# A change to a kernel

A Trainium2 kernel in raw Bass. Each change is traced through the code before it is run; then its result is given, and at the end why.

## The reference

~~~python
import numpy as np
import jax
import jax.numpy as jnp
def _softmax(x, axis=-1):
    return jax.nn.softmax(x, axis=axis)
def _gelu(x):
    return jax.nn.gelu(x, approximate=True)
def _silu(x):
    return jax.nn.silu(x)
def _sigmoid(x):
    return jax.nn.sigmoid(x)
def _layernorm(x, axis=-1, eps=1e-05):
    m = jnp.mean(x, axis=axis, keepdims=True)
    v = jnp.var(x, axis=axis, keepdims=True)
    return (x - m) / jnp.sqrt(v + eps)
def _scatter_add(tgt, idx, src, axis=0):
    return tgt.at[idx].add(src)
def _segment_sum(src, seg, n):
    return jax.ops.segment_sum(src, seg, n)
kernel_name = 'mk_flamingo_gated_d1_seqx_r4_69797d'
def setup_inputs(seed: int=0):
    np.random.seed(seed)
    _w = jnp.asarray
    def _rec_inputs():
        import jax
        import jax.numpy as jnp
        _rk = jax.random.key(seed)
        x = 7.22e-05 + 1 * jax.random.normal(jax.random.fold_in(_rk, 1), (1, 2048, 256), jnp.float32)
        _lenS = 2048 - jax.random.randint(jax.random.fold_in(_rk, 7), (1,), 0, max(1, 2048 // 4) + 1, jnp.int32)
        _lenS2 = 1601 - jax.random.randint(jax.random.fold_in(_rk, 8), (1,), 0, max(1, 1601 // 4) + 1, jnp.int32)
        _ctx_1024P = jax.random.normal(jax.random.fold_in(_rk, 11), (1, 16, 256), jnp.float32)
        _ctx_1024c = jax.random.dirichlet(jax.random.fold_in(_rk, 511), 0.3 * jnp.ones((16,), jnp.float32), (1, 1601))
        _ctx_1024t = jnp.einsum('bsk,bkd->bsd', _ctx_1024c, _ctx_1024P)
        _ctx_1024t = _ctx_1024t * jax.lax.rsqrt(jnp.mean(jnp.square(_ctx_1024t)) + 1e-12) * 0.953939
        ctx_1024 = 4.13588e-05 + 0.999923 * (_ctx_1024t + 0.3 * jax.random.normal(jax.random.fold_in(_rk, 611), (1, 1601, 256), jnp.float32))
        _g = jax.random.normal(jax.random.fold_in(_rk, 9001), (2, 1), jnp.float32)
        _g = jnp.sign(_g) * jnp.maximum(jnp.abs(_g), 1.0) + (_g == 0) * 1.0
        g_xattn = _g[0]
        g_ffn = _g[1]
        return (x, ctx_1024, g_xattn, g_ffn)
    x, ctx_1024, g_xattn, g_ffn = _rec_inputs()
    def _L0_xattn_setup():
        import jax, jax.numpy as jnp
        import numpy as np
        KDIM = 64
        key = jax.random.key(seed)
        ks = jax.random.split(key, 7)
        B, S, M, H, D = (4, 512, 256, 16, 64)
        q = jax.random.normal(ks[0], (B, S, M), dtype=jnp.float32)
        k = jax.random.normal(ks[1], (B, S, M), dtype=jnp.float32)
        v = jax.random.normal(ks[2], (B, S, M), dtype=jnp.float32)
        sc = 1.0 / np.sqrt(M)
        Wq = jax.random.normal(ks[3], (H, M, D), dtype=jnp.float32) * sc
        Wk = jax.random.normal(ks[4], (H, M, D), dtype=jnp.float32) * sc
        Wv = jax.random.normal(ks[5], (H, M, D), dtype=jnp.float32) * sc
        Wo = jax.random.normal(ks[6], (H * D, M), dtype=jnp.float32) * (1.0 / np.sqrt(H * D))
        return {'q': q, 'k': k, 'v': v, 'Wq': Wq, 'Wk': Wk, 'Wv': Wv, 'Wo': Wo}
    _L0_xattn_all = _L0_xattn_setup()
    _L0_xattn_in = {k: v for k, v in _L0_xattn_all.items() if k in ('Wq', 'Wk', 'Wv', 'Wo')}
    del _L0_xattn_all
    def _L0_ffn_setup():
        import jax, jax.numpy as jnp
        import numpy as np
        BLOCK = 32
        W_BITS = 4
        ACT_BITS = 16
        def act_qdq(x):
            qmax = 2.0 ** (ACT_BITS - 1) - 1.0
            scale = jnp.maximum(jnp.max(jnp.abs(x)) / qmax, 1e-12)
            return jnp.clip(jnp.round(x / scale), -qmax - 1.0, qmax) * scale
        def fixed_qdq_u16(x):
            scale = 1.0 / 65536.0
            return jnp.clip(jnp.round(x / scale), 0.0, 65535.0) * scale
        def lpbq_dequant(w):
            O, I = w.shape
            qmax = 2.0 ** (W_BITS - 1) - 1.0
            wb = w.reshape(O, I // BLOCK, BLOCK)
            s = jnp.maximum(jnp.max(jnp.abs(wb), axis=-1, keepdims=True) / qmax, 1e-12)
            wq = jnp.clip(jnp.round(wb / s), -qmax - 1.0, qmax) * s
            return wq.reshape(O, I)
        key = jax.random.key(seed)
        k1, k2, k3, k4 = jax.random.split(key, 4)
        B, S, H, I = (2, 1024, 256, 768)
        x = jax.random.normal(k1, (B, S, H), jnp.float32)
        w_gate = jax.random.normal(k2, (I, H), jnp.float32) * 0.02
        w_up = jax.random.normal(k3, (I, H), jnp.float32) * 0.02
        w_down = jax.random.normal(k4, (H, I), jnp.float32) * 0.02
        return {'x': x, 'w_gate': w_gate, 'w_up': w_up, 'w_down': w_down}
    _L0_ffn_all = _L0_ffn_setup()
    _L0_ffn_in = {k: v for k, v in _L0_ffn_all.items() if k in ('w_gate', 'w_up', 'w_down')}
    del _L0_ffn_all
    return {'x': x, 'ctx_1024': ctx_1024, 'g_xattn': g_xattn, 'g_ffn': g_ffn, 'L0_xattn_Wq': _L0_xattn_in['Wq'], 'L0_xattn_Wk': _L0_xattn_in['Wk'], 'L0_xattn_Wv': _L0_xattn_in['Wv'], 'L0_xattn_Wo': _L0_xattn_in['Wo'], 'L0_ffn_w_gate': _L0_ffn_in['w_gate'], 'L0_ffn_w_up': _L0_ffn_in['w_up'], 'L0_ffn_w_down': _L0_ffn_in['w_down']}
def reference(x, ctx_1024, g_xattn, g_ffn, L0_xattn_Wq, L0_xattn_Wk, L0_xattn_Wv, L0_xattn_Wo, L0_ffn_w_gate, L0_ffn_w_up, L0_ffn_w_down):
    import jax
    import jax.numpy as jnp
    def _L0_xattn_ref(q, k, v, Wq, Wk, Wv, Wo):
        import jax, jax.numpy as jnp
        import numpy as np
        KDIM = 64
        Q = jnp.einsum('bsm,hmd->bhsd', q, Wq)
        K = jnp.einsum('bsm,hmd->bhsd', k, Wk)
        V = jnp.einsum('bsm,hmd->bhsd', v, Wv)
        scores = jnp.einsum('bhsd,bhtd->bhst', Q, K) / jnp.sqrt(jnp.asarray(KDIM, Q.dtype))
        A = jax.nn.softmax(scores, axis=-1)
        O = jnp.einsum('bhst,bhtd->bhsd', A, V)
        B, H, S, D = O.shape
        Ocat = jnp.transpose(O, (0, 2, 1, 3)).reshape(B, S, H * D)
        return Ocat @ Wo
    def _L0_ffn_ref(x, w_gate, w_up, w_down):
        import jax, jax.numpy as jnp
        import numpy as np
        BLOCK = 32
        W_BITS = 4
        ACT_BITS = 16
        def act_qdq(x):
            qmax = 2.0 ** (ACT_BITS - 1) - 1.0
            scale = jnp.maximum(jnp.max(jnp.abs(x)) / qmax, 1e-12)
            return jnp.clip(jnp.round(x / scale), -qmax - 1.0, qmax) * scale
        def fixed_qdq_u16(x):
            scale = 1.0 / 65536.0
            return jnp.clip(jnp.round(x / scale), 0.0, 65535.0) * scale
        def lpbq_dequant(w):
            O, I = w.shape
            qmax = 2.0 ** (W_BITS - 1) - 1.0
            wb = w.reshape(O, I // BLOCK, BLOCK)
            s = jnp.maximum(jnp.max(jnp.abs(wb), axis=-1, keepdims=True) / qmax, 1e-12)
            wq = jnp.clip(jnp.round(wb / s), -qmax - 1.0, qmax) * s
            return wq.reshape(O, I)
        x = act_qdq(x)
        up = act_qdq(x @ lpbq_dequant(w_up).T)
        gate = act_qdq(x @ lpbq_dequant(w_gate).T)
        sig = fixed_qdq_u16(jax.nn.sigmoid(gate))
        gate = act_qdq(gate * sig)
        o = act_qdq(gate * up)
        return o @ lpbq_dequant(w_down).T
    x = x + jnp.tanh(g_xattn[0]) * _L0_xattn_ref(_layernorm(x, axis=-1), ctx_1024, ctx_1024, L0_xattn_Wq, L0_xattn_Wk, L0_xattn_Wv, L0_xattn_Wo)
    x = x + jnp.tanh(g_ffn[0]) * _L0_ffn_ref(_layernorm(x, axis=-1), L0_ffn_w_gate, L0_ffn_w_up, L0_ffn_w_down)
    return x
_drawn_inputs = setup_inputs
def setup_inputs(seed=0):
    import zlib
    import numpy as np
    out = dict(_drawn_inputs(seed))
    spreads = {}
    factors = {}
    for name, (base, spread) in spreads.items():
        noise = np.random.default_rng([zlib.crc32(name.encode()), seed]).standard_normal(out[name].shape)
        drawn = base * np.exp(spread * noise) if base else spread * noise
        out[name] = jnp.asarray(drawn.astype(out[name].dtype))
    for name, factor in factors.items():
        out[name] = (out[name] * factor).astype(out[name].dtype)
    return out
~~~

## The kernel

This version passes the check below. Parts that the changes do not touch are left out, as marked.

~~~python
import concourse.bass as bass
from concourse import mybir
from contextlib import ExitStack
import numpy as np
F32 = mybir.dt.float32
F32R = mybir.dt.float32r
I16 = mybir.dt.int16
I32 = mybir.dt.int32
ALU = mybir.AluOpType
ACT = mybir.ActivationFunctionType
AX = mybir.AxisListType
S = 2048
T = 1601
M = 256
H = 16
D = 64
F = 768
BLOCK = 32
P = 128
KT = M // P
FT = F // P
PAIRS = H // 2
CHUNK = 512
CHUNKS = S // CHUNK
TOK = S // P
TT = -(-T // P)
TLAST = T - (TT - 1) * P
TE = T + 1
STEPS = CHUNKS * TT
HALF = 400
MPIECES = [(0, HALF), (HALF, HALF), (2 * HALF, HALF + 2), (TE - HALF - 2, HALF + 2)]
UNITS = (TOK // CHUNKS) * len(MPIECES)
RING = 4
SCALE = float(D) ** -0.5
EPS = 1e-5
ROUND = 1.5 * 2.0 ** 23
QMAX = 2.0 ** 15 - 1
WMAX = 2.0 ** 3 - 1
TINY = 1e-12
SIG = 65536.0
N_TURNED = 24
ACT_TURNED = [0, 2, 4, 6, 8]
DVE_TURNED = [n for n in range(N_TURNED) if n not in ACT_TURNED]
N_WT = 8
N_DN = 3
W_STEPS = 12
WEIGHTS_AT = [i for i in range(1, STEPS) if i % TT not in (2, 9)][:2 * W_STEPS]
TURNED_AT = [39, 40, 46, 47, 48, 49, 50, 51]
LAYERNORM_AT = [36, 37, 40, 44, 48, 50]
ACT_ROUNDS = [0, 1, 3, 4]
POOL_TILES = [1, 3]
DVE_UP = [0, 2, 4]
DVE_TILES = [it for it in range(FT) if it not in POOL_TILES]
X, GATE, UP, GS, OUT = range(5)
OUT3 = ["D3'", "Oa3'", "Ob3'"]
PREP = [f"{k}{n}" for k in "KQV" for n in range(4)]
BEFORE_M = ["K0", "K1", "K2", "K3", "Q0"]
WITHIN_M = {2: "Q1", 5: "V0", 8: "V1", 11: "V2", 14: "V3"}
PROLOGUE = BEFORE_M + [WITHIN_M[n] for n in sorted(WITHIN_M)] + ["T0"]
D_AT, OA_AT, OB_AT, T_AT, PREP_AT = 2, 5, 6, 11, (7, 9, 12)
FULL = {}
for _c in range(CHUNKS):
    _d = "3'" if _c == 0 else str(_c - 1)
    FULL.update({TT * _c + _i: _n for _i, _n in (
        (D_AT, "D" + _d), (OA_AT, "Oa" + _d), (OB_AT, "Ob" + _d), (T_AT, f"T{(_c + 1) % CHUNKS}"),
        *((PREP_AT[_k], PREP[3 * _c + _k]) for _k in range(3)))})
FIRST = {i: n for i, n in FULL.items() if n != "Ob3'"}
FIRST.update(dict(zip(sorted((D_AT, PREP_AT[0], OA_AT)), ("Q2+", "Q3+", "K0"))))
LAST = {i: n for i, n in FULL.items() if n not in PREP + ["T0"]}
LAST.update({i: f"W{n}" for n, i in enumerate(TURNED_AT)})
assert len(LAST) == 4 * CHUNKS - 1 + N_WT
UNITS_AT = [1, 2, 1, 1, 1, 1, 2, 1, 1, 2, 1, 1, 1]
LEAD = 2
EARLY = sum(UNITS_AT[-LEAD:])
QUARTERS = {3: (0, 1), 4: (2, 3)}
def desk_order(first=False, last=False):
    return FIRST if first else LAST if last else FULL
def desk_before(p, name):
    def at(order):
        return [order[i] for i in sorted(order)].index(name)
    if isinstance(p, int) and p == -1:
        return PROLOGUE.index(name)
    if isinstance(p, int) and p == 0:
        return len(PROLOGUE) + at(FIRST)
    ahead = len(PROLOGUE) + len(FIRST) - len(FULL)
    if isinstance(p, int) and p == PAIRS:
        return ahead + len(FULL) * (PAIRS - 1) + len(LAST) + OUT3.index(name)
    return p * len(FULL) + (ahead + at(LAST if isinstance(p, int) and p == PAIRS - 1 else FULL))
def prepared(p, name, b):
    return (p, 1 - b) if name.endswith("+") else (p + 1, b)
def units_at(i, last=False):
    c, t = i // TT, i % TT
    table = UNITS_AT
    if t < TT - LEAD:
        chunk, done = c + 1, EARLY + sum(table[:t])
    else:
        chunk, done = c + 2, sum(table[TT - LEAD:t])
    if last and chunk >= CHUNKS:
        return [], chunk
    return list(range(done, done + table[t])), chunk
def ug_made(it):
    return 2 * (it + 1) - sum(1 for t in DVE_UP if t <= it)
assert sum(UNITS_AT) == UNITS
def gated_block(nc, x, ctx, g_xattn, g_ffn, wq, wk, wv, wo, w_gate, w_up, w_down, out):
    whole = ExitStack()
    with whole:
        def sem(name):
            return whole.enter_context(nc.semaphore(name))
        def keep(name, shape, dt=F32):
            return whole.enter_context(nc.sbuf_tensor(name, shape, dt))
        xacc = keep("xacc", [P, TOK, M])
        ident = keep("ident", [P, P])
        ones = keep("ones", [P, D])
        gates = keep("gates", [P, 2])
        tg = keep("tg", [P, 2])
        st = keep("st", [P, TOK, 6])
        mv = keep("mv", [P, TOK, 2])
        sd = keep("sd", [P, TOK])
        rs = keep("rs", [P, TOK])
        epst = keep("epst", [P, 1])
        ones1 = keep("ones1", [1, P])
        hi_x = keep("hi_x", [P, TOK])
        lo_x = keep("lo_x", [P, TOK])
        rsi = keep("rsi", [P, TOK])
        tgs = keep("tgs", [P, 1])
        lanes = keep("lanes", [P, 5, 6])
        part = keep("part", [P, 5])
        big = keep("big", [1, 5])
        unit = keep("unit", [1, 5])
        raw = keep("raw", [1, 5])
        inv = keep("inv", [1, 5])
# ... lines 132 to 136 left out
        def sb(name, shape, dt=F32):
            return att.enter_context(nc.sbuf_tensor(name, shape, dt))
        def pair_buffers(b):
            q_hi.append(sb(f"q_hi{b}", [P, S], F32R))
            q_lo.append(sb(f"q_lo{b}", [P, S], F32R))
            k_hi.append(sb(f"k_hi{b}", [P, TE], F32R))
            k_lo.append(sb(f"k_lo{b}", [P, TE], F32R))
            v_pair.append(sb(f"v_pair{b}", [P, TT, P]))
        q_hi, q_lo, k_hi, k_lo, v_pair = [], [], [], [], []
        pair_buffers(0)
        xnT = sb("xnT", [P, KT, S])
        ctxT = sb("ctxT", [P, KT, TE])
        pair_buffers(1)
        ctx_nat = [v_pair[b][:, :, :] for b in range(2)]
        psum_p = sb("psum_p", [P, 2, 2 * CHUNK])
        o_sb = sb("o_sb", [P, 2, CHUNK])
# ... lines 153 to 155 left out
        w_o = sb("w_o", [P, M])
        mx = sb("mx", [P, 2, TOK // CHUNKS, len(MPIECES)])
        nm = sb("nm", [P, 2 * TOK // CHUNKS])
        nmT = sb("nmT", [2 * TOK // CHUNKS, P], F32R)
        att.close()
        ffn = ExitStack()
        def sf(name, shape, dt=F32):
            return ffn.enter_context(nc.sbuf_tensor(name, shape, dt))
        def one_after_the_other(first, *then):
            with ExitStack() as scope:
                buffer = scope.enter_context(nc.sbuf_tensor(*first))
            others = [sf(*t) for t in then]
            size = [sum(4 // (2 if dt == I16 else 1) * int(np.prod(shape[1:])) for _, shape, dt in ts)
                    for ts in ((first,), then)]
            if size[0] > size[1]:
                sf(first[0] + "_rest", [P, (size[0] - size[1]) // 4])
            return buffer, others
        w_nat, (xq_lo,) = one_after_the_other(("w_nat", [P, 2 * FT, M], F32), ("xq_lo", [P, KT, S], F32R))
# ... lines 174 to 189 left out
        sc = [whole.enter_context(nc.psum_tensor(f"scores{b}", [P, 2 * CHUNK], F32)) for b in range(2)]
        mb = whole.enter_context(nc.psum_tensor("mb", [P, 2 * CHUNK], F32))
        ob = whole.enter_context(nc.psum_tensor("ob", [P, CHUNK], F32))
        desk = whole.enter_context(nc.psum_tensor("desk", [P, CHUNK], F32))
# ... lines 194 to 203 left out
        took_act, took_dve = sem("took_act"), sem("took_dve")
        desk_full, desk_free = sem("desk_full"), sem("desk_free")
        hi_ready, zeroed = sem("hi_ready"), sem("zeroed")
        max_full, max_free, nm_ready = sem("max_full"), sem("max_free"), sem("nm_ready")
# ... lines 208 to 228 left out
        def turned_from(n):
            if n < 8:
                kt, c = n // 4, n % 4
                tiles = range(4 * c, min(4 * c + 4, TT))
                return [(ctx_nat[kt][0:key_tile(t), t, :], key_tile(t)) for t in tiles], ctx_in[kt], 32
            if n < 24:
                kt, c = n % 2, n % 8 // 2
                src = [((xn if n < 16 else xn2)[:, 4 * c + j, kt * P:(kt + 1) * P], P) for j in range(4)]
                return (src, xn_ready, 4 * c + 4) if n < 16 else (src, xq_ready, c + 1)
        def weights_from(n):
            if n < 8:
                base, kt, g = n // 4 * FT, n % 4 // 2, n % 2
                return [w_nat[:, base + 3 * g + j, kt * P:(kt + 1) * P] for j in range(3)], W_STEPS * (n // 4 + 1)
            outs = wd_nat[:, :, :].rearrange("p (o a) m -> p o (a m)", o=M // P)
            return [outs[:, o, k * P:(k + 1) * P]
                    for k in (2 * (n - N_WT), 2 * (n - N_WT) + 1) for o in range(M // P)], 3 * W_STEPS
        def turned_to(n):
            kt, c = (n // 4, n % 4) if n < 8 else (n % 2, n % 8 // 2)
            dst = ctxT if n < 8 else xnT if n < 16 else xq_hi
            if n < 8 and c == 3:
                return ctxT[:, kt, c * CHUNK:T], TLAST, ctxT[:, kt, T:TE]
            return dst[:, kt, c * CHUNK:(c + 1) * CHUNK], CHUNK
        def weights_to(n):
            if n < N_WT:
                return w_hi[:, n // 4, n % 4 // 2, 3 * P * (n % 2):3 * P * (n % 2 + 1)], 3 * P
            return w_dn[:, 2 * (n - N_WT):2 * (n - N_WT) + 2, :].rearrange("p a m -> p (a m)"), CHUNK
        def prologue_bank(name):
            n = PROLOGUE.index(name)
            return mb[:, (n - 2) * CHUNK:(n - 1) * CHUNK] if n in (2, 3) else (desk, ob)[n % 2][:, :]
        def result(j):
            return (quad + [mb[:, 0:CHUNK], mb[:, CHUNK:], ob[:, :], desk[:, :]])[j % 8][:, 0:M]
        def key_tile(t):
            return TLAST if t == TT - 1 else P
        def k_cols(c):
            return c * CHUNK, min(CHUNK, TE - c * CHUNK)
        block = whole.enter_context(nc.Block())
        @block.sync
        def _(sp):
            for b in range(KT):
                sp.dma_start(ctx_nat[b][:, 0:TT - 1, :],
                             ctx[0, 0:(TT - 1) * P, b * P:(b + 1) * P].rearrange("(j p) m -> p j m", p=P))\
                  .then_inc(ctx_in[b], 16)
                sp.dma_start(ctx_nat[b][0:TLAST, TT - 1, :], ctx[0, (TT - 1) * P:T, b * P:(b + 1) * P])\
                  .then_inc(ctx_in[b], 16)
            def load(k, q):
                n = "qkv".index(k)
                for h in range(2):
                    sp.dma_start(w_qkv[n][:, :, h * D:(h + 1) * D], (wq_v, wk_v, wv_v)[n][q, :, :, h, :])\
                      .then_inc((wq_in, wk_in, wv_in)[n], 16)
            def send_shift(p, c):
                sp.wait_ge(desk_free, desk_before(p, f"T{c}") + 1)
                for h in range(2):
                    sp.dma_start(shift[h * D:h * D + 1, c % 2, :].bitcast(F32),
                                 nmT[4 * h:4 * h + 4, :].bitcast(F32)).then_inc(shift_in, 16)
            def window(p, b, first=False, last=False):
                if not last:
                    order = desk_order(first, last)
                    sp.wait_ge(desk_full, desk_before(p, order[min(order)]))
                    load("k", p + 1)
                    load("v", p + 1)
                    if first:
                        sp.wait_ge(desk_full, desk_before(p, "Q3+") + 1)
                    load("q", p + 1)
                else:
                    sp.wait_ge(pv_done, p * STEPS)
                    sp.dma_start(w_nat[:, 0:FT, :], w_gate.rearrange("(j p) m -> p j m", p=P)).then_inc(wf_in[0], 16)
                    sp.dma_start(w_nat[:, FT:2 * FT, :], w_up.rearrange("(j p) m -> p j m", p=P)).then_inc(wf_in[1], 16)
                if not first:
                    sp.wait_ge(desk_full, desk_before(p, "Ob3'") + 1)
                    sp.dma_start(w_o[:, :], wo_v[p]).then_inc(wo_in, 16)
                for c in range(1, CHUNKS):
                    send_shift(p, c)
                if not last:
                    send_shift(p, 0)
            load("k", 0)
            for c in range(4):
                sp.dma_start(xacc[:, 4 * c:4 * c + 4, :], x_v[:, 4 * c:4 * c + 4, :]).then_inc(x_in[c], 16)
            for k in "qv":
                load(k, 0)
            sp.dma_start(gates[:, 0:1], g_xattn.unsqueeze(0).broadcast_to([P, 1])).then_inc(g_in, 16)
            sp.dma_start(gates[:, 1:2], g_ffn.unsqueeze(0).broadcast_to([P, 1])).then_inc(g_in, 16)
            sp.dma_start(w_o[:, :], wo_v[0]).then_inc(wo_in, 16)
            sp.wait_ge(zeroed, 4)
            send_shift(-1, 0)
            window(0, 0, first=True)
            with sp.Fori(0, PAIRS // 2 - 1) as n:
                window(1 + 2 * n, 1)
                window(2 + 2 * n, 0)
            window(PAIRS - 1, 1, last=True)
            sp.wait_ge(desk_full, desk_before(PAIRS, "Ob3'") + 1)
            sp.dma_start(wd_nat[:, :, :].rearrange("p (o a) m -> p o (a m)", o=M // P),
                         w_down.rearrange("(o p) m -> p o m", p=P)).then_inc(wf_in[2], 16)
            for c in range(4):
                sp.wait_ge(dn_free, 4 * c + 4)
                sp.dma_start(out_v[:, 4 * c:4 * c + 4, :], xacc[:, 4 * c:4 * c + 4, :]).then_inc(y_out, 16)
            sp.wait_ge(y_out, 64)
        @block.gpsimd
        def _(pool):
# ... lines 327 to 340 left out
            def add(p, i):
                c, t, rows = i // TT, i % TT, key_tile(i % TT)
                if t == 0:
                    return
                acc = psum_p[0:rows, c % 2, :]
                pool.wait_ge(exp_done, p * STEPS + (i + 1))
                if t == 1:
                    if not (isinstance(p, int) and p == 0 and c < 2):
                        before = (p - 1, "D2") if c == 0 else (p, "D3'" if c == 1 else f"D{c - 2}")
                        pool.wait_ge(desk_full, desk_before(*before) + 1)
                    nc.gpsimd.tensor_tensor(acc, ring[:, (i - 1) % RING, :], ring[:, i % RING, :],
                                            ALU.add).then_inc(added, 2)
# ... lines 353 to 355 left out
            def window(p):
                for i in range(STEPS):
                    add(p, i)
# ... lines 359 to 362 left out
            window(PAIRS - 1)
            for c in range(CHUNKS):
                xc = xn2[:, 4 * c:4 * c + 4, :]
                pool.wait_ge(x_cen, 4 * c + 4)
# ... lines 367 to 371 left out
                pool.wait_ge(ug_int, ug_made(it))
                nc.gpsimd.tensor_scalar(up[:, it, :], int_a[it % 2], 1.0, 0.0, ALU.mult, ALU.add).then_inc(o_pool, 1)
                nc.gpsimd.tensor_scalar(gate[:, it, :], int_b[it % 2], 1.0, 0.0, ALU.mult, ALU.add).then_inc(o_pool, 1)
                pool.wait_ge(o_pool, 3 * n + 2)
                nc.gpsimd.tensor_tensor(gate[:, it, :], gate[:, it, :], up[:, it, :], ALU.mult).then_inc(o_pool, 1)
        @block.scalar
        def _(act):
            def take_turned(n, dst, cols, extra=None):
                act.wait_ge(turned, n + 1)
                last = nc.scalar.activation(dst, quad[n % 4][:, 0:cols], ACT.Copy)
                if extra is not None:
                    last = nc.scalar.activation(extra, quad[n % 4][:, cols - 1:cols], ACT.Copy)
                last.then_inc(took_act, 1)
            def desk_piece(p, name, b):
                k = name[0]
                n = int(name[1]) if k in "QKVT" else 0
                prologue = isinstance(p, int) and p == -1
                bank = prologue_bank(name) if prologue else desk
                if k in "QK":
                    _, to = prepared(p, name, b)
                    c0, w = (n * CHUNK, CHUNK) if k == "Q" else k_cols(n)
                    act.wait_ge(desk_full, desk_before(p, name) + 1)
                    nc.scalar.activation((q_hi if k == "Q" else k_hi)[to][:, c0:c0 + w], bank[:, 0:w], ACT.Copy)\
                      .then_inc(hi_ready, 1)
                if k == "W":
                    dst, w = weights_to(int(name[1:]))
                    act.wait_ge(desk_full, desk_before(p, name) + 1)
                    nc.scalar.activation(dst, desk[:, 0:w], ACT.Copy)\
                       .then_inc(w_split, 1)
                if k == "V":
                    act.wait_ge(desk_full, desk_before(p, name) + 1)
                    if n < 3:
                        nc.scalar.activation(v_pair[b][:, 4 * n:4 * n + 4, :],
                                             bank[:, :].rearrange("p (a d) -> p a d", d=P), ACT.Copy)\
                          .then_inc(desk_free, 1)
                    else:
                        nc.scalar.activation(v_pair[b][0:TLAST, TT - 1, :], bank[0:TLAST, 0:P], ACT.Copy)\
                          .then_inc(desk_free, 1)
                if k == "T":
                    act.wait_ge(desk_full, desk_before(p, name) + 1)
                    if not (isinstance(p, int) and p == -1):
                        act.wait_ge(shift_in, p * (32 * CHUNKS) + 32 * (n or CHUNKS))
                    nc.scalar.activation(nmT[:, :], bank[0:2 * TOK // CHUNKS, 0:P], ACT.Copy).then_inc(desk_free, 1)
            act.wait_ge(consts, 1)
            nc.scalar.activation(sd[:, 0:1], epst[:, :], ACT.Sqrt).then_inc(table_in, 1)
            for n in range(0, 8, 2):
                take_turned(n, *turned_to(n))
            for name in PROLOGUE:
                if name == "K2":
                    act.wait_ge(stats, TOK)
                    act.wait_ge(table_in, 1)
                    nc.scalar.activation(sd[:, :], mv[:, :, 1], ACT.Sqrt, bias=epst[:, :]).then_inc(sd_ready, 1)
                    act.wait_ge(g_in, 32)
                    nc.scalar.activation(tg[:, :], gates[:, :], ACT.Tanh).then_inc(tg_ready, 1)
                if name == "Q0":
                    take_turned(8, *turned_to(8))
                desk_piece(-1, name, 0)
            def exp(p, i):
                rows = key_tile(i % TT)
                act.wait_ge(sc_full, p * STEPS + (i + 1))
                if not (isinstance(p, int) and p == 0 and i < RING):
                    act.wait_ge(pv_done, p * STEPS + (i - RING + 1))
                    act.wait_ge(added, p * STEPS + (i - RING + 1))
                nc.scalar.activation(ring[0:rows, i % RING, :], sc[i % 2][0:rows, :], ACT.Exp, scale=SCALE)\
                  .then_inc(exp_done, 1)
            def copy_o(p, c):
                act.wait_ge(pv_done, p * STEPS + TT * (c + 1))
                if c < 2:
                    if not (isinstance(p, int) and p == 0):
                        act.wait_ge(desk_full, desk_before(p - 1, "Ob2") + 1 if c == 0 else desk_before(p, "Ob3'") + 1)
                else:
                    act.wait_ge(desk_full, desk_before(p, f"Ob{c - 2}") + 1)
                nc.scalar.activation(o_sb[:, c % 2, :], ob[:, :], ACT.Copy).then_inc(o_copied, 1)
            def window(p, b, first=False, last=False):
                for i in range(STEPS):
                    exp(p, i)
                    name = desk_order(first, last).get(i)
                    if name:
                        desk_piece(p, name, 1 - b)
                    if i and i % TT == 0:
                        copy_o(p, i // TT - 1)
                copy_o(p, CHUNKS - 1)
            window(0, 0, first=True)
            with act.Fori(0, PAIRS // 2 - 1) as n:
                window(1 + 2 * n, 1)
# ... lines 457 to 460 left out
            for n in range(16, N_TURNED):
                dst, cols = turned_to(n)
                act.wait_ge(turned, n + 1)
                nc.scalar.activation(dst, quad[n % 4], ACT.Copy, bias=-ROUND).then_inc(x_split, 1)
            def take_product(n):
                dst, m = (gate, n) if n < 4 * FT else (up, n - 4 * FT)
                act.wait_ge(fg_full, n + 1)
                nc.scalar.activation(dst[:, m // 4, m % 4 * CHUNK:(m % 4 + 1) * CHUNK], quad[n % 4], ACT.Copy)\
                   .then_inc(fg_free, 1)
            for n in range(4 * FT + 4):
# ... lines 471 to 474 left out
            for it in range(FT):
                if it:
                    for c in range(4):
                        take_product(4 * FT + 4 * it + c)
                    if it >= FT - N_DN:
                        dst, w = weights_to(N_WT + it - (FT - N_DN))
                        act.wait_ge(wd_full, it - (FT - N_DN) + 1)
                        nc.scalar.activation(dst, desk[:, 0:w], ACT.Copy).then_inc(wd_free, 1)
                if it >= 2:
                    act.wait_ge(gs_ready, it - 1)
                if it:
                    nc.scalar.activation(int_a[it % 2], gate[:, it, :], ACT.Copy, scale=scb[:, GATE, 1:2])\
                       .then_inc(g_int, 1)
                    act.wait_ge(g_int, it)
# ... lines 489 to 493 left out
            for it in range(FT):
# ... lines 495 to 498 left out
                if it not in DVE_UP:
                    nc.scalar.activation(int_a[it % 2], up[:, it, :], ACT.Copy, scale=scb[:, UP, 1:2])\
                      .then_inc(ug_int, 1)
                nc.scalar.activation(int_b[it % 2], gate[:, it, :], ACT.Copy, scale=scb[:, GS, 1:2]).then_inc(ug_int, 1)
            act.wait_ge(gm_ready, 4)
            for it in ACT_ROUNDS:
                nc.scalar.activation(gate[:, it, :], gate[:, it, :], ACT.Copy, bias=ROUND,
                                     scale=scb[:, OUT, 1:2]).then_inc(o_rnd, 1)
        @block.vector
        def _(dve):
            def layernorm_stats(tiles, base):
                for j in tiles:
                    if base == 0 and j % 4 == 0:
                        dve.wait_ge(x_in[j // 4], 16)
                    nc.vector.bn_stats(st[:, j, :], xacc[:, j, :]).then_inc(ln_stats, 1)
                for j in tiles:
                    dve.wait_ge(ln_stats, base + j + 1)
                    nc.vector.bn_aggr(mv[:, j, :], st[:, j, :]).then_inc(stats, 1)
            def take_turned(n, dst, cols, extra=None):
                dve.wait_ge(turned, n + 1)
                last = nc.vector.tensor_copy(dst, quad[n % 4][:, 0:cols])
                if extra is not None:
                    last = nc.vector.tensor_copy(extra, quad[n % 4][:, cols - 1:cols])
                last.then_inc(took_dve, 1)
            def unit_max(g, n, deep):
                bank = mpair[(g * UNITS + n) % 3] if deep else mpair[0]
                j, u = n // 4, n % 4
                if n == 0 and not (isinstance(g, int) and g == 0):
                    dve.wait_ge(nm_ready, g)
                dve.wait_ge(max_full, g * UNITS + (n + 1))
                nc.vector.tensor_reduce(mx[:, :, j, u], bank[:, :, 0:MPIECES[u][1]], AX.X, ALU.max)\
                  .then_inc(max_free, 1)
                if n == UNITS - 1:
                    dve.wait_ge(max_free, g * UNITS + UNITS)
                    nc.vector.tensor_reduce(nm[:, :], mx[:, :, :, :].rearrange("p h j u -> p (h j) u"), AX.X,
                                            ALU.max, negate=True).then_inc(nm_ready, 1)
            def desk_piece(p, name, b):
                k = name[0]
                if k in "QK":
                    q, to = prepared(p, name, b)
                    n = int(name[1])
                    c0, w = (n * CHUNK, CHUNK) if k == "Q" else k_cols(n)
                    bank = prologue_bank(name) if isinstance(p, int) and p == -1 else desk
                    hi, lo = (q_hi, q_lo) if k == "Q" else (k_hi, k_lo)
                    dve.wait_ge(hi_ready, q * 8 + (PREP.index(name[:2]) + 1))
                    nc.vector.tensor_tensor(lo[to][:, c0:c0 + w], bank[:, 0:w], hi[to][:, c0:c0 + w].bitcast(F32),
                                            ALU.subtract).then_inc(desk_free, 1)
                if k == "O":
                    c, u = int(name[2]), "ab".index(name[1])
                    dve.wait_ge(desk_full, desk_before(p, name) + 1)
                    dst = xacc[:, 4 * c + 2 * u:4 * c + 2 * u + 2, :]
                    nc.vector.scalar_tensor_tensor(out=dst, in0=desk[:, :].rearrange("p (a m) -> p a m", m=M),
                                                   scalar=tg[:, 0:1], in1=dst, op0=ALU.mult, op1=ALU.add)\
                      .then_inc(desk_free, 1)
                if k == "W":
                    n = int(name[1:])
                    hi, w = weights_to(n)
                    lo = w_lo[:, n // 4, n % 4 // 2, 3 * P * (n % 2):3 * P * (n % 2 + 1)]
                    dve.wait_ge(w_split, n + 1)
                    nc.vector.tensor_tensor(lo, desk[:, 0:w], hi.bitcast(F32), ALU.subtract).then_inc(desk_free, 1)
            def normalise(done, q, p, name):
                cols = slice(q * P, (q + 1) * P)
                if q == 0:
                    dve.wait_ge(desk_full, desk_before(p, name) + 1)
                    dve.wait_ge(o_copied, done + 1)
                nc.vector.reciprocal(desk[:, cols], desk[:, cols]).then_inc(den_inv, 1)
                dve.wait_ge(den_inv, done * 4 + (q + 1))
                o = o_sb[:, int(name[1]) % 2, cols]
                op = nc.vector.tensor_tensor(o, o, desk[:, cols], ALU.mult)
                if q == 3:
                    op.then_inc(desk_free, 1)
            def quantise_weights(step):
                n, k, half = step // W_STEPS, step % W_STEPS // 2, step % 2
                each = FT * M // BLOCK // 2
                blocks = slice((2 * n + half) * each, (2 * n + half + 1) * each)
                first = half * FT // 2 + (n * FT if n < 2 else 0)
                wb = (w_nat if n < 2 else wd_nat)[:, first:first + FT // 2, :].rearrange("p a (k i) -> p (a k) i", i=BLOCK)
                if k == 0:
                    dve.wait_ge(wf_in[n], 16)
                    op = nc.vector.tensor_reduce(wmax[:, blocks], wb, AX.X, ALU.max, apply_absolute_value=True)
                else:
                    dve.wait_ge(w_step, step - 1)
                if k == 1:
                    op = nc.vector.tensor_scalar(wsc[:, blocks], wmax[:, blocks], 1.0 / WMAX, TINY, ALU.mult, ALU.max)
                if k == 2:
                    op = nc.vector.reciprocal(winv[:, blocks], wsc[:, blocks])
                if k == 3:
                    op = nc.vector.tensor_tensor(wb, wb, winv[:, blocks].unsqueeze(2).broadcast_to([P, each, BLOCK]),
                                                 ALU.mult)
                if k == 4:
                    op = nc.vector.tensor_scalar(wb, wb, ROUND, ROUND, ALU.add, ALU.subtract)
                if k == 5:
                    op = nc.vector.tensor_tensor(wb, wb, wsc[:, blocks].unsqueeze(2).broadcast_to([P, each, BLOCK]),
                                                 ALU.mult)
                op.then_inc(w_step, 1)
            def second_layernorm(tiles, p, name):
                dve.wait_ge(desk_free, desk_before(p, name) + 1)
                layernorm_stats(tiles, TOK)
                tiles = slice(tiles[0], tiles[-1] + 1)
                nc.vector.tensor_reduce(hi_x[:, tiles], xacc[:, tiles, :], AX.X, ALU.max).then_inc(x_range, 1)
                nc.vector.tensor_reduce(lo_x[:, tiles], xacc[:, tiles, :], AX.X, ALU.min).then_inc(x_range, 1)
            for n in range(1, 8, 2):
                take_turned(n, *turned_to(n))
            layernorm_stats(range(TOK), 0)
            for name in ("K0", "K1"):
                desk_piece(-1, name, 0)
            dve.wait_ge(sd_ready, 1)
            nc.vector.reciprocal(rs[:, :], sd[:, :]).then_inc(rs_ready, 1)
            dve.wait_ge(rs_ready, 1)
            for j in range(TOK):
                nc.vector.tensor_scalar(xn[:, j, :], xacc[:, j, :], mv[:, j, 0:1], rs[:, j:j + 1],
                                        ALU.subtract, ALU.mult).then_inc(xn_ready, 1)
                if j == 7:
                    take_turned(9, *turned_to(9))
            for name in ("K2", "K3"):
                desk_piece(-1, name, 0)
            for n in range(10, 14):
                take_turned(n, *turned_to(n))
            desk_piece(-1, "Q0", 0)
            for n in range(14, 16):
                take_turned(n, *turned_to(n))
            for n in range(UNITS):
                unit_max(0, n, True)
                if WITHIN_M.get(n) == "Q1":
                    desk_piece(-1, "Q1", 0)
            for n in range(EARLY):
                unit_max(1, n, True)
            def window(p, b, first=False, last=False):
                for i in range(STEPS):
                    c, t = i // TT, i % TT
                    units, chunk = units_at(i, last)
                    for n in units[:1]:
                        unit_max(p * CHUNKS + chunk, n, False)
                    if t in QUARTERS and not (first and c == 0):
                        for q in QUARTERS[t]:
                            normalise(p * CHUNKS + (c - 1), q, p, "D3'" if c == 0 else f"D{c - 1}")
                    for n in units[1:]:
                        unit_max(p * CHUNKS + chunk, n, False)
                    name = desk_order(first, last).get(i)
                    if name:
                        desk_piece(p, name, 1 - b)
                    if last and i in WEIGHTS_AT:
                        quantise_weights(WEIGHTS_AT.index(i))
                    if last and i in LAYERNORM_AT:
                        half = LAYERNORM_AT.index(i)
                        second_layernorm(range(2 * half, 2 * half + 2), p, f"Ob{half // 2}")
            dve.wait_ge(tg_ready, 1)
            window(0, 0, first=True)
            with dve.Fori(0, PAIRS // 2 - 1) as n:
                window(1 + 2 * n, 1)
                window(2 + 2 * n, 0)
            window(PAIRS - 1, 1, last=True)
            for q in range(4):
                normalise(PAIRS * CHUNKS - 1, q, PAIRS, "D3'")
            for name in OUT3:
                desk_piece(PAIRS, name, 0)
                if name[0] == "O":
                    first_tile = TOK - 4 + 2 * "ab".index(name[1])
                    second_layernorm(range(first_tile, first_tile + 2), PAIRS, name)
            def lane_maxima(n, it, src):
                nc.vector.tensor_reduce(lanes[:, n, it:it + 1], src, AX.X, ALU.max,
                                        apply_absolute_value=True).then_inc(lane_max, 1)
            def global_scales(k, n, m):
                dve.wait_ge(gm_row, k + 1)
                nc.vector.tensor_reduce(big[:, n:m], mb[0:1, 0:(m - n) * P].rearrange("a (t p) -> a t p", p=P),
                                        AX.X, ALU.max).then_inc(gm_step, 1)
                dve.wait_ge(gm_step, 5 * k + 1)
                dve.wait_ge(gm_unit, k)
                nc.vector.scalar_tensor_tensor(out=raw[:, n:m], in0=big[:, n:m], scalar=1.0 / QMAX,
                                               in1=unit[:, n:m], op0=ALU.mult, op1=ALU.mult).then_inc(gm_step, 1)
                dve.wait_ge(gm_step, 5 * k + 2)
# ... lines 670 to 678 left out
            def largest(n, m, count, tiles):
                dve.wait_ge(lane_max, count)
                nc.vector.tensor_reduce(part[:, n:m], lanes[:, n:m, 0:tiles], AX.X, ALU.max).then_inc(gm_part, 1)
# ... lines 682 to 716 left out
            for it in range(FT):
# ... lines 718 to 720 left out
                nc.vector.scalar_tensor_tensor(out=gate[:, it, :], in0=int_s[it % 2], scalar=SIG - 1,
                                               in1=int_a[it % 2], op0=ALU.min, op1=ALU.mult).then_inc(gs_ready, 1)
                dve.wait_ge(gs_ready, it + 1)
                lane_maxima(GS, it, gate[:, it, :])
# ... lines 725 to 761 left out
        def _(pe):
            def mm(out_, lhsT, rhs, start=True, stop=True):
                return nc.tensor.matmul(out_, lhsT, rhs, start=start, stop=stop)
            def copied_out(n):
                if n in ACT_TURNED:
                    pe.wait_ge(took_act, ACT_TURNED.index(n) + 1)
                else:
                    pe.wait_ge(took_dve, DVE_TURNED.index(n) + 1)
            def turn(n):
                src, ready, value = turned_from(n)
                pe.wait_ge(ready, value)
                if n >= 4:
                    copied_out(n - 4)
                at = 0
                for ap, rows in src:
                    last = nc.tensor.transpose(quad[n % 4][:, at:at + rows], ap, ident[0:rows, 0:rows])
                    at += rows
                last.then_inc(turned, 1)
            def desk_piece(p, name, b):
                k = name[0]
                n = int(name[1:].rstrip("'+")) if k in "QKVTDW" else 0
                bank = prologue_bank(name) if isinstance(p, int) and p == -1 else desk
                if k in "QKV":
                    q, _ = prepared(p, name, b)
                    if n == 0:
                        pe.wait_ge({"Q": wq_in, "K": wk_in, "V": wv_in}[k], q * 32 + 32)
                if k == "W":
                    src, value = weights_from(n)
                    pe.wait_ge(w_step, value)
                if k == "D":
                    done = p * STEPS + (0 if name.endswith("'") else TT * (n + 1))
                    pe.wait_ge(added, done)
                if k == "O":
                    n = int(name[2])
                    if not name.endswith("'"):
                        pe.wait_ge(wo_in, p * 16 + 16)
                if k == "T":
                    pe.wait_ge(nm_ready, p * CHUNKS + ((n or CHUNKS) + 1))
                if k == "W":
                    pe.wait_ge(desk_free, desk_before(p, name))
                    for j, ap in enumerate(src):
                        last = nc.tensor.transpose(desk[:, j * P:(j + 1) * P], ap, ident[:, :])
                elif not (isinstance(p, int) and p == -1):
                    pe.wait_ge(desk_free, desk_before(p, name))
                elif name[0] in "VT":
                    pe.wait_ge(desk_free, desk_before(p, name))
                elif desk_before(p, name) >= 4:
                    pe.wait_ge(desk_free, desk_before(p, name) - 3)
                if k in "QK":
                    src, w = (xnT, w_qkv[0]) if k == "Q" else (ctxT, w_qkv[1])
                    c0, cols = (n * CHUNK, CHUNK) if k == "Q" else k_cols(n)
                    for kt in range(KT):
                        last = mm(bank[:, 0:cols], w[:, kt, :], src[:, kt, c0:c0 + cols], kt == 0, kt == KT - 1)
                if k == "V":
                    for t in range(4 * n, min(4 * n + 4, TT)):
                        rows = key_tile(t)
                        for kt in range(KT):
                            last = mm(bank[0:rows, (t % 4) * P:(t % 4 + 1) * P], ctxT[:, kt, t * P:t * P + rows],
                                      w_qkv[2][:, kt, :], kt == 0, kt == KT - 1)
                if k == "T":
                    last = nc.tensor.transpose(bank[0:2 * TOK // CHUNKS, 0:P], nm[:, :], ident[:, :])
                if k == "D":
                    for h in range(2):
                        last = mm(desk[h * D:(h + 1) * D, :], ones[:, :],
                                  psum_p[:, int(name[1]) % 2, h * CHUNK:(h + 1) * CHUNK])
                if k == "O":
                    for j in range(2):
                        tok = (2 * "ab".index(name[1]) + j) * P
                        last = mm(desk[:, j * M:(j + 1) * M], o_sb[:, n % 2, tok:tok + P], w_o[:, :])
                last.then_inc(desk_full, 1)
            def unit_scores(q, c, n, b, deep):
                bank = mpair[(c * UNITS + n) % 3] if deep else mpair[0]
                j, u = c * 4 + n // 4, n % 4
                if n == 0:
                    pe.wait_ge(hi_ready, q * 8 + (len(BEFORE_M) + c))
                if not deep:
                    pe.wait_ge(max_free, q * (CHUNKS * UNITS) + (c * UNITS + n))
                elif c * UNITS + n >= 3:
                    pe.wait_ge(max_free, c * UNITS + n - 2)
# ... lines 841 to 847 left out
            def scores(p, i, b):
                c, t = i // TT, i % TT
                rows = key_tile(t)
                if t == 0:
                    pe.wait_ge(shift_in, p * (32 * CHUNKS) + 32 * (c + 1))
                if isinstance(p, int) and p == 0 and i < 2:
                    pe.wait_ge(max_free, UNITS + EARLY)
# ... lines 855 to 864 left out
            def values(p, i, b):
                c, t = i // TT, i % TT
                rows = key_tile(t)
                pe.wait_ge(exp_done, p * STEPS + (i + 1))
                if isinstance(p, int) and p == 0 and i == 0:
                    pe.wait_ge(desk_free, len(PROLOGUE))
                elif t == 0:
                    pe.wait_ge(o_copied, p * CHUNKS + c)
                for h in range(2):
                    last = mm(ob[h * D:(h + 1) * D, :], v_pair[b][0:rows, t, h * D:(h + 1) * D],
                              ring[0:rows, i % RING, h * CHUNK:(h + 1) * CHUNK], t == 0, t == TT - 1)
                last.then_inc(pv_done, 1)
            def window(p, b, first=False, last=False):
                for i in range(STEPS):
                    units, chunk = units_at(i, last)
                    ahead = (p, chunk) if chunk < CHUNKS else (p + 1, chunk - CHUNKS)
                    ub = b if chunk < CHUNKS else 1 - b
                    scores(p, i, b)
                    if len(units) > 1:
                        unit_scores(*ahead, units[0], ub, False)
                    name = desk_order(first, last).get(i)
                    if name:
                        desk_piece(p, name, 1 - b)
                    if len(units) == 1:
                        unit_scores(*ahead, units[0], ub, False)
                    if i:
                        values(p, i - 1, b)
                    if len(units) > 1:
                        unit_scores(*ahead, units[1], ub, False)
                values(p, STEPS - 1, b)
# ... lines 895 to 923 left out
            def find_scales(k, n, m):
                pe.wait_ge(gm_part, k + 1)
                for t in range(n, m):
                    last = mm(mb[0:1, (t - n) * P:(t - n + 1) * P], part[:, t:t + 1], ident[:, :])
                last.then_inc(gm_row, 1)
                pe.wait_ge(gm_step, 5 * k + 5)
                mm(mb[:, CHUNK:CHUNK + 2 * (m - n)], ones1[0:1, :],
                   sc1[0:1, n:m, :].rearrange("a t c -> a (t c)")).then_inc(gm_bc, 1)
# ... lines 932 to 936 left out
            def product(n):
                m, it, c = n // (4 * FT), n % (4 * FT) // 4, n % 4
                if n >= 4:
                    pe.wait_ge(fg_free, n - 3)
                terms = [(w, x_, kt) for kt in range(KT) for w, x_ in ((w_hi, xq_hi), (w_lo, xq_hi), (w_hi, xq_lo))]
                for k, (w, x_, kt) in enumerate(terms):
                    last = mm(quad[n % 4], w[:, m, kt, it * P:(it + 1) * P],
                              x_[:, kt, c * CHUNK:(c + 1) * CHUNK], k == 0, k == len(terms) - 1)
                last.then_inc(fg_full, 1)
# ... lines 946 to 963 left out
            def down(j, it):
                last = mm(result(j), gate[:, it, j * P:(j + 1) * P], w_dn[:, it, :], it == 0, it == FT - 1)
                if it == FT - 1:
                    last.then_inc(dn_full, 1)
# ... lines 968 to 975 left out
_INS = ["x", "ctx_1024", "g_xattn", "g_ffn", "L0_xattn_Wq", "L0_xattn_Wk", "L0_xattn_Wv", "L0_xattn_Wo",
        "L0_ffn_w_gate", "L0_ffn_w_up", "L0_ffn_w_down"]
def kernel(**inputs):
# ... lines 979 to 982 left out
    for name in _INS:
        a = np.ascontiguousarray(inputs[name])
        arrays[f"in_{name}"] = a
        args.append(nc.dram_tensor(f"in_{name}", a.shape, mybir.dt.from_np(a.dtype), kind="ExternalInput").ap())
    args.append(nc.dram_tensor("out_0", (1, S, M), F32, kind="ExternalOutput").ap())
# ... lines 988 to 991 left out
~~~

## The check

Each version is built for the chip and then run in the instruction-level simulator with its race detector on. The run must end, and the outputs must be finite and agree with the reference within bounds. A version can fail by a data race, a semaphore race, a deadlock, NaN or inf, wrong values, a read of memory that it has not written, or a refusal by the build. The simulator fills memory that was never written with NaN and refuses most reads of bytes that still belong to an earlier tile. The race detector takes semaphore waits and drains, with what follows from them, as order. Queue order serves between TensorE's matmuls and transposes, except in the row-tile case below; on another engine it does not order a compute instruction's write after an earlier compute instruction's read, whatever the distance. It also counts as data races, when nothing orders them, two engines on one PSUM bank and 32-partition quadrant, reads included; two matmuls from different row tiles of one tiling mode into one bank and quadrant; and two Pool instructions in which different Q7 cores both read or both write the same 16 partitions, the cores being counted from each operand's start partition. A wait on an engine's compute instruction covers its earlier compute instructions. Most reads of SBUF or PSUM bytes last written under another tensor's name are refused, padding included.

## Change 1, to the kernel above

~~~diff
--- before.py
+++ after.py
@@ -45,7 +45,7 @@
 N_DN = 3
 W_STEPS = 12
 WEIGHTS_AT = [i for i in range(1, STEPS) if i % TT not in (2, 9)][:2 * W_STEPS]
-TURNED_AT = [39, 40, 46, 47, 48, 49, 50, 51]
+TURNED_AT = [38, 39, 40, 47, 48, 49, 50, 51]
 LAYERNORM_AT = [36, 37, 40, 44, 48, 50]
 ACT_ROUNDS = [0, 1, 3, 4]
 POOL_TILES = [1, 3]
@@ -55,24 +55,23 @@
 OUT3 = ["D3'", "Oa3'", "Ob3'"]
 PREP = [f"{k}{n}" for k in "KQV" for n in range(4)]
 BEFORE_M = ["K0", "K1", "K2", "K3", "Q0"]
-WITHIN_M = {2: "Q1", 5: "V0", 8: "V1", 11: "V2", 14: "V3"}
+WITHIN_M = {2: "Q1", 6: "V0", 10: "V1", 14: "V2"}
 PROLOGUE = BEFORE_M + [WITHIN_M[n] for n in sorted(WITHIN_M)] + ["T0"]
-D_AT, OA_AT, OB_AT, T_AT, PREP_AT = 2, 5, 6, 11, (7, 9, 12)
+D_AT, OA_AT, OB_AT, T_AT, PREP_AT = 2, 6, 7, 11, (0, 9, 12)
 FULL = {}
 for _c in range(CHUNKS):
     _d = "3'" if _c == 0 else str(_c - 1)
     FULL.update({TT * _c + _i: _n for _i, _n in (
         (D_AT, "D" + _d), (OA_AT, "Oa" + _d), (OB_AT, "Ob" + _d), (T_AT, f"T{(_c + 1) % CHUNKS}"),
-        *((PREP_AT[_k], PREP[3 * _c + _k]) for _k in range(3)))})
+        *((PREP_AT[_k], (["V3+"] + PREP)[3 * _c + _k]) for _k in range(3)))})
 FIRST = {i: n for i, n in FULL.items() if n != "Ob3'"}
-FIRST.update(dict(zip(sorted((D_AT, PREP_AT[0], OA_AT)), ("Q2+", "Q3+", "K0"))))
+FIRST.update({D_AT: "Q2+", OA_AT: "Q3+"})
 LAST = {i: n for i, n in FULL.items() if n not in PREP + ["T0"]}
 LAST.update({i: f"W{n}" for n, i in enumerate(TURNED_AT)})
-assert len(LAST) == 4 * CHUNKS - 1 + N_WT
+assert len(LAST) == 4 * CHUNKS + N_WT
 UNITS_AT = [1, 2, 1, 1, 1, 1, 2, 1, 1, 2, 1, 1, 1]
 LEAD = 2
 EARLY = sum(UNITS_AT[-LEAD:])
-QUARTERS = {3: (0, 1), 4: (2, 3)}
 def desk_order(first=False, last=False):
     return FIRST if first else LAST if last else FULL
 def desk_before(p, name):
@@ -98,6 +97,7 @@
     if last and chunk >= CHUNKS:
         return [], chunk
     return list(range(done, done + table[t])), chunk
+QUARTERS = {3: (0, 1), 4: (2, 3)}
 def ug_made(it):
     return 2 * (it + 1) - sum(1 for t in DVE_UP if t <= it)
 assert sum(UNITS_AT) == UNITS
@@ -282,8 +282,7 @@
                                  nmT[4 * h:4 * h + 4, :].bitcast(F32)).then_inc(shift_in, 16)
             def window(p, b, first=False, last=False):
                 if not last:
-                    order = desk_order(first, last)
-                    sp.wait_ge(desk_full, desk_before(p, order[min(order)]))
+                    sp.wait_ge(desk_full, desk_before(p, "V3+") + 1)
                     load("k", p + 1)
                     load("v", p + 1)
                     if first:
@@ -399,13 +398,14 @@
                     nc.scalar.activation(dst, desk[:, 0:w], ACT.Copy)\
                        .then_inc(w_split, 1)
                 if k == "V":
+                    _, to = prepared(p, name, b)
                     act.wait_ge(desk_full, desk_before(p, name) + 1)
                     if n < 3:
-                        nc.scalar.activation(v_pair[b][:, 4 * n:4 * n + 4, :],
+                        nc.scalar.activation(v_pair[to][:, 4 * n:4 * n + 4, :],
                                              bank[:, :].rearrange("p (a d) -> p a d", d=P), ACT.Copy)\
                           .then_inc(desk_free, 1)
                     else:
-                        nc.scalar.activation(v_pair[b][0:TLAST, TT - 1, :], bank[0:TLAST, 0:P], ACT.Copy)\
+                        nc.scalar.activation(v_pair[to][0:TLAST, TT - 1, :], bank[0:TLAST, 0:P], ACT.Copy)\
                           .then_inc(desk_free, 1)
                 if k == "T":
                     act.wait_ge(desk_full, desk_before(p, name) + 1)
@@ -627,16 +627,16 @@
                 for i in range(STEPS):
                     c, t = i // TT, i % TT
                     units, chunk = units_at(i, last)
-                    for n in units[:1]:
+                    if len(units) > 1:
+                        unit_max(p * CHUNKS + chunk, units[0], False)
+                    name = desk_order(first, last).get(i)
+                    if name:
+                        desk_piece(p, name, 1 - b)
+                    for n in units[-1:]:
                         unit_max(p * CHUNKS + chunk, n, False)
                     if t in QUARTERS and not (first and c == 0):
                         for q in QUARTERS[t]:
                             normalise(p * CHUNKS + (c - 1), q, p, "D3'" if c == 0 else f"D{c - 1}")
-                    for n in units[1:]:
-                        unit_max(p * CHUNKS + chunk, n, False)
-                    name = desk_order(first, last).get(i)
-                    if name:
-                        desk_piece(p, name, 1 - b)
                     if last and i in WEIGHTS_AT:
                         quantise_weights(WEIGHTS_AT.index(i))
                     if last and i in LAYERNORM_AT:
~~~

### Trace

**1. Hunks, in order.**
- `TURNED_AT`: moves the W pieces of the last window.
- `WITHIN_M`, and so `PROLOGUE`: drops V3, moves V0..V2, and changes which bank T0 gets.
- `OA_AT`, `OB_AT`, `PREP_AT` and `FULL`: shift the desk slots and add `"V3+"`.
- `FIRST`: two replacements instead of three.
- The assert on `LAST` becomes 4*CHUNKS + N_WT.
- `QUARTERS`: only moved in the file.
- SP `window`: now waits for V3+ to be full before the loads into `w_qkv`.
- ACT V piece: writes `v_pair[to]`.
- DVE `window`: order of units, desk piece and normalise.

**2. Tables.** TT=13, TLAST=65, STEPS=52. The prep list is V3+,K0,K1,K2,K3,Q0,Q1,Q2,Q3,V0,V1,V2. Its slots are 0,9,12,13,22,25,26,35,38,39,48,51. D sits at 2,15,28,41; Oa at 6,19,32,45; Ob at 7,20,33,46; T at 11,24,37,50. None collide, so FULL has 24 entries. FIRST drops 7, and 2 and 6 become Q2+ and Q3+: 23 entries. LAST keeps 12 of D/O, T1..T3 and V3+, which is 16, and adds W at 38,39,40,47..51, all free (50 was T0, removed). The total is 24 = 4*4+8, so the assert holds.

**3. Do the piece counts still line up?** PROLOGUE is K0..K3,Q0,Q1,V0,V1,V2,T0, ten long. In window 0 the first piece counts 10. `ahead` = 10+23-24 = 9. Window 1 starts at 24+9 = 33 = 10+23. The symbolic form for p-1=0, such as `desk_before(p - 1, "Ob2")`, gives 9+at(FULL), equal to 10+at(FIRST) because FIRST lacks one earlier entry. Window 7 uses LAST, and PAIRS follows at 9+168+24. All consistent.

**4. T0 moves to bank `ob`.** `prologue_bank` gives (desk, ob)[9%2] = ob. V1 used ob at index 7. T0 on PE takes `name[0] in "VT"` and waits `desk_free` >= 9, so V1 and V2 are out. ACT copies `bank[0:8, 0:P]` and increments to 10. The next writer of ob is `values(0, 0, b)`, which waits `desk_free` >= `len(PROLOGUE)` = 10. SP's `send_shift(-1, 0)` also waits 10. V3+ on desk waits 10. Ordered. The PE prologue loop lies in the omitted lines; the printed DVE loop only tests for "Q1", still at n=2.

**5. Does V3+ aim at the right pair and buffer?** Every engine calls `desk_piece(p, name, 1 - b)`. `prepared` returns (p, 1-(1-b)) = (p, b) for a "+". ACT writes `v_pair[b][0:65, 12, :]`. V0..V2 have no "+", so `to` = 1-b as before; in the prologue `desk_piece(-1, name, 0)` gives to=0. PE parses n=3 after `rstrip("'+")`, so t runs over 12 only, 65 rows, into desk[0:65, 0:128]. ACT reads the same area. DVE does nothing for V.

**6. Is v tile 12 written before `values` reads it?** Pair p reads it first at t=12, which PE issues at i=13. Before that, D3' (or Q2+ in window 0) at i=2 makes PE wait `desk_free` >= `desk_before`, which includes V3+'s increment from ACT. Tiles 0..11: V2 at 51 of the previous window is released before PE issues V3+ at i=0, and `values(p, 0)` comes at i=1. In window 0, T0's wait of 9 covers V2. Overwriting is safe: for p≥2 the previous user of v_pair[b] is pair p-2, whose matmuls precede V3+'s on PE, in windows 0 and 1 it is the context (`ctx_nat`), whose transposes precede V3+'s on PE too, and ACT waits `desk_full` of V3+.

**7. Weights of V3+.** It needs pair p's `w_qkv[2]`. V0 waited on `wv_in`; V3+ has n≠0 and does not wait again. SP must not overwrite first: it waits `desk_before(p, "V3+") + 1` on `desk_full`, so the matmul is complete before `load("v", p + 1)`. The k and q weights were last read by K3/Q3 of the window before, earlier on PE. In window 0 Q2+ and Q3+ still use q, and SP waits for Q3+ at i=6 before `load("q", ...)`. The last window does no such load.

**8. New: a read of `ctxT` in the last window.** FFN tensors reuse the attention space, and the last window starts filling them. Could one fall on ctxT before V3+ reads it? `w_nat` is the first FFN tensor, 12*256*4 = 12288 bytes; the first attention tensors are q_hi0 and q_lo0, 16384 bytes, so its DMA (after `pv_done` >= 364) stays off ctxT and off pair 7's buffers 1. The other placements are partly left out. Their earliest printed writers are DVE's `quantise_weights` at i=1 and W0's copy at i=38. At i=0 there is one unit, and PE issues it after V3+; DVE's `unit_max` at i=0 waits `max_full` of it, so anything DVE writes at i=1 follows V3+. W0's copy waits a later `desk_full`. Ordered wherever they lie.

**9. Split halves.** `hi_ready` counts run K0..K3,Q0..Q3 in the new order too; prologue 6, then Q2+=7, Q3+=8, then pair 1 from 9. Units of pair p+1 chunk 0 start at i=37 and need (p+1)*8+5, given by Q0 at 25; chunk 1 at 50 needs Q1 at 26; chunk 2 at 11 of the next window needs Q2 at 35. In window 0 chunk 2 at 11 needs Q2+ at 2 and chunk 3 at 24 needs Q3+ at 6. Low halves: V0 at 39 waits for Q3's release, before the next window; K0 at 9 waits for Q3+'s. Part of `scores` is omitted; this chain orders it regardless.

**10. Does DVE's new order deadlock?** PE at a step with two units: unit, desk piece, values, unit. DVE: unit, desk piece, unit. With one unit: PE desk piece, unit; DVE the same. With none, `units[-1:]` is empty. Each DVE wait follows PE's issue order. K and Q also need ACT, whose `exp(i)` needs `scores(i)`, issued first. ACT's `exp` further needs values and added of i-4, earlier.

**11. Normalise.** It runs at t=3,4, after D at 2, and no desk piece lies at 3..5, so Oa at 6 waits for the quarter-3 increment. `o_copied` comes from ACT at t=0. copy_o for c=1 at i=26 waits Ob3' at 7; c=2 at 39 waits Ob0 at 20. The wo load waits Ob3' at 7 and is needed at 19.

**12. T and W.** T_n at t=11 needs the chunk finished at t=10. T0 at 50 needs shift 3, sent after T3 at 37; V2 at 51 follows. Quantising takes 24 steps ending at i=29, before W0 at 38. LAYERNORM at 36, 40 and 48 follow Ob0 at 20, Ob1 at 33 and Ob2 at 46.

**13. Weighing.** No fault was found. The riskiest new access is V3+'s read of `ctxT` and `w_qkv[2]` in a window that used to be free of preparation. SP's `desk_before(p, "V3+") + 1` closes the weights, and the `max_full` wait in `unit_max` closes the reused space. What remains uncertain is the omitted PE prologue. The forecast is that the version passes.

Verdict before the run: it passes the check (chance of passing: 88 in 100).

### Result

The version passed the check. It also gave the right result on a Trainium2 chip.

## Why change 1 passed

A near version gave wrong values:

~~~text
output 0 (1, 2048, 256): relative error 2.548e-02 (under 2e-2 is asked for); farthest at (0, 90, 22): -0.5702508091926575 for -0.7694764137268066
~~~

From that version to this one:

~~~diff
--- before.py
+++ after.py
@@ -399,11 +399,12 @@
                        .then_inc(w_split, 1)
                 if k == "V":
+                    _, to = prepared(p, name, b)
                     act.wait_ge(desk_full, desk_before(p, name) + 1)
                     if n < 3:
-                        nc.scalar.activation(v_pair[b][:, 4 * n:4 * n + 4, :],
+                        nc.scalar.activation(v_pair[to][:, 4 * n:4 * n + 4, :],
                                              bank[:, :].rearrange("p (a d) -> p a d", d=P), ACT.Copy)\
                           .then_inc(desk_free, 1)
                     else:
-                        nc.scalar.activation(v_pair[b][0:TLAST, TT - 1, :], bank[0:TLAST, 0:P], ACT.Copy)\
+                        nc.scalar.activation(v_pair[to][0:TLAST, TT - 1, :], bank[0:TLAST, 0:P], ACT.Copy)\
                           .then_inc(desk_free, 1)
                 if k == "T":
~~~

The passing kernel prepared all of pair p+1's values inside window p. This change moves the last key tile into its own pair's window as `V3+`, so its target buffer flips while V0 to V2 keep theirs.

The windows of PE, ACT and DVE call `desk_piece(p, name, 1 - b)`. In `prepared`, a name ending in "+" returns `(p, 1 - b)` of that argument, the current pair's buffer; any other name returns the argument itself. Hence `_, to = prepared(p, name, b)` and `v_pair[to][0:TLAST, TT - 1, :]` put 65 rows where `values(p, 12, b)` reads them. PE issues that at i=13, after the desk piece at i=2 has waited for `V3+`'s `desk_free`.

The near version wrote `v_pair[b]`, which is the other pair's buffer. By the code, pair p≥1 then used tile 12 from pair p-1. Pair 0 found raw context, because `ctx_nat` is a view of `v_pair`. Both are finite and written under that tensor's name, so neither NaN nor a refusal follows. 65 of 1601 keys carry wrong values, which fits relative error 2.548e-02. The message names no tile, so that link is likely; the rule comes from the code, and the only lines that differ are these.

The trace in hindsight. Step 5 decided it: it derived that "+" names resolve to buffer b, the very line the near version lacks.

Two steps are false. Step 2: "FULL has 24 entries" and "FIRST drops 7, and 2 and 6 become Q2+ and Q3+: 23 entries"; four chunks of seven names give 28 and 27. Step 3: "10+23-24" should be 10+27-28, still 9; "24+9 = 33 = 10+23" should be 28+9 = 37 = 10+27; "9+168+24" should be 9+196+24. The one-entry difference is kept, so its conclusion stands.

LAST's 24 and the assert recount correctly. The pass settles step 4's doubt about the unprinted PE prologue loop. Step 8 worked around the left-out FFN placements.

To carry over. When a double-buffered preparation step moves from the previous window into its own, recheck which buffer index each engine passes for it, and what finite data the wrong buffer would hold.
